# Kernel prologue: first-load order, constant and diagonal load semaphores, buffer-release handshakes, and placement of the gate coefficients

A Trainium2 kernel in raw Bass, reviewed for correctness before it was run.

## The reference

~~~python
import numpy as np
import jax
import jax.numpy as jnp
def _softmax(x, axis=-1):
    return jax.nn.softmax(x, axis=axis)
def _gelu(x):
    return jax.nn.gelu(x, approximate=True)
def _silu(x):
    return jax.nn.silu(x)
def _sigmoid(x):
    return jax.nn.sigmoid(x)
def _layernorm(x, axis=-1, eps=1e-5):
    m = jnp.mean(x, axis=axis, keepdims=True)
    v = jnp.var(x, axis=axis, keepdims=True)
    return (x - m) / jnp.sqrt(v + eps)
def _scatter_add(tgt, idx, src, axis=0):
    return tgt.at[idx].add(src)
def _segment_sum(src, seg, n):
    return jax.ops.segment_sum(src, seg, n)
kernel_name = 'mk_adj_preln_d1_adj_256_38f256'
def setup_inputs(seed: int = 0):
    np.random.seed(seed)
    _w = jnp.asarray
    def _rec_inputs():
        import jax
        import jax.numpy as jnp
        _gk = jax.random.key(seed)
        x = -0.0005207 + 1.001 * jax.random.normal(jax.random.fold_in(_gk, 1), (8192, 256), jnp.float32)
        _w = (1.0 + jnp.arange(8192, dtype=jnp.float32)) ** -0.5
        _w = _w / _w.mean()
        _pij = jnp.clip(0.000488281 * _w[:, None] * _w[None, :], 0.0, 1.0)
        _a = jax.random.uniform(jax.random.fold_in(_gk, 2), (8192, 8192)) < _pij
        _a = jnp.logical_or(_a, jnp.eye(8192, dtype=bool))
        _af = _a.astype(jnp.float32)
        adj = _af
        return x, adj
    x, adj = _rec_inputs()
    def _L0_gnn_setup():
        import jax, jax.numpy as jnp
        import numpy as np
        N = 8192
        F = 256
        NEG_INF = -9000000000000000.0
        ALPHA = 0.2
        THRESH = 1e-06
        key = jax.random.key(seed)
        k1, k2, k3, k4 = jax.random.split(key, 4)
        x = jax.random.normal(k1, (N, F), jnp.float32)
        h0 = jax.random.normal(k2, (N, F), jnp.float32)
        limit = float(np.sqrt(6.0 / (2 * F + 1)) * 1.414)
        a = jax.random.uniform(k3, (2 * F, 1), jnp.float32, -limit, limit)
        temp = jnp.zeros((5,), jnp.float32)
        adj = jax.random.bernoulli(k4, 0.005, (N, N)).astype(jnp.float32)
        adj = jnp.maximum(adj, jnp.eye(N, dtype=jnp.float32))
        return {'x': x, 'h0': h0, 'a': a, 'temp': temp, 'adj': adj, 'l': 1}
    _L0_gnn_all = _L0_gnn_setup()
    _L0_gnn_in = {k: v for k, v in _L0_gnn_all.items() if k in ('h0', 'a', 'temp', )}
    del _L0_gnn_all
    return {
        "x": x,
        "adj": adj,
        "L0_gnn_h0": _L0_gnn_in["h0"],
        "L0_gnn_a": _L0_gnn_in["a"],
        "L0_gnn_temp": _L0_gnn_in["temp"],
    }
def reference(x, adj, L0_gnn_h0, L0_gnn_a, L0_gnn_temp):
    import jax
    import jax.numpy as jnp
    def _L0_gnn_ref(x, h0, a, temp, adj, l):
        import jax, jax.numpy as jnp
        import numpy as np
        N = 8192
        F = 256
        NEG_INF = -9000000000000000.0
        ALPHA = 0.2
        THRESH = 1e-06
        Fdim = x.shape[1]
        feat_1 = x @ a[:Fdim]
        feat_2 = x @ a[Fdim:]
        e = jax.nn.leaky_relu(feat_1 + feat_2.T, ALPHA)
        att = jnp.where(adj > 0, e, NEG_INF)
        U = jax.nn.softmax(att, axis=1)
        P = 0.5 * U
        prop_u = U @ x
        rowsum = jnp.sum(U * P, axis=1)
        coe = jax.nn.sigmoid(temp)
        xi = x * rowsum[:, None]
        feat_odd = prop_u - xi
        feat_even = x + prop_u - xi
        feat = coe[2] * feat_odd + (1.0 - coe[2]) * feat_even
        sgn = jnp.sign(feat)
        mod = jnp.abs(feat)
        mod = jnp.where(mod > THRESH, mod - THRESH, 0.0)
        feat = mod * sgn
        pu = U @ feat
        feat_odd2 = feat - coe[3] * pu
        feat_even2 = pu + feat_odd2 * rowsum[:, None]
        feat_odd2 = coe[0] * feat_odd2 + (1.0 - coe[0]) * h0
        out = coe[1] * feat_even2 + (1.0 - coe[1]) * feat_odd2
        return out
    h = jnp.maximum(_layernorm(x, axis=-1), 0.0)
    x = x + _L0_gnn_ref(h, L0_gnn_h0, L0_gnn_a, L0_gnn_temp, adj, 1)
    return x
_drawn_inputs = setup_inputs
def setup_inputs(seed=0):
    import zlib
    import numpy as np
    out = dict(_drawn_inputs(seed))
    spreads = {'L0_gnn_temp': (0.0, 0.8)}
    factors = {}
    for name, (base, spread) in spreads.items():
        noise = np.random.default_rng([zlib.crc32(name.encode()), seed]).standard_normal(out[name].shape)
        drawn = base * np.exp(spread * noise) if base else spread * noise
        out[name] = jnp.asarray(drawn.astype(out[name].dtype))
    for name, factor in factors.items():
        out[name] = (out[name] * factor).astype(out[name].dtype)
    return out
~~~

## The kernel before

This version passed the check below.

Parts that the change does not touch are left out, as marked.

~~~python
import concourse.bass as bass
from concourse import mybir
from contextlib import ExitStack
fp32 = mybir.dt.float32
i32 = mybir.dt.int32
bf16 = mybir.dt.bfloat16
ALU = mybir.AluOpType
ACT = mybir.ActivationFunctionType
AX = mybir.AxisListType
def adj_preln_kernel(nc, x, adj, h0, a, temp, out):
    N, F = x.shape
    P = 128
    NT = N // P
    AUG = F + 8
    COL_F2, COL_F1 = F, F + 1
    GT = 8
    HALF = N // 2
    NG = NT // GT
    NS = NT - 1
    CW = 1024
    CB = CW // P
    CP = N // CW // 2
    K = 24
    KR = 16
    KL = 16
    HEAD = 8
    KG = 4
    KC0 = KR + 2
    RING = 4
    FW = 512
    NB = N // FW
    EMPTY = float(-2 ** (NB + 8))
    J0 = float(127 * FW - 1)
    OUT = float(2 * N)
    DENSE = 1000.0
    NEG = 9.0e15
    BIG = 2.0 ** 53
    ALPHA = 0.2
    THRESH = 1e-6
    EPS = 1e-5
    ctx = ExitStack()
    with ctx:
        def sb(name, shape, dt=fp32):
            return ctx.enter_context(nc.sbuf_tensor(name, shape, dt))
        def pb(name, shape, dt=fp32):
            return ctx.enter_context(nc.psum_tensor(name, shape, dt))
        def sem(name):
            return ctx.enter_context(nc.semaphore(name))
        haug_d = nc.dram_tensor("haug_d", (N, AUG), fp32).ap()
        feat_d = nc.dram_tensor("feat_d", (N, F), fp32).ap()
        f2_d = nc.dram_tensor("f2_d", (NT, P), fp32).ap()
        f3_d = nc.dram_tensor("f3_d", (3, NT, P), bf16).ap()
        dense_d = nc.dram_tensor("dense_d", (N, F), fp32).ap()
        pt_d = nc.dram_tensor("pt_d", (NT, P, N), fp32).ap()
        sc_d = nc.dram_tensor("sc_d", (P, N), fp32).ap()
# ... lines 56 to 64 left out
        INVZ = sb("INVZ", [P, NT])
        ROWS = sb("ROWS", [P, NT])
        WI = sb("WI", [P, 2 * NT * KR])
        IDX = WI[:, NT * KR:].bitcast(i32).rearrange("p (t k) -> p t k", k=KR)
        JT = sb("JT", [P, NT], i32)
        WGT = WI[:, 0:NT * KR].rearrange("p (t k) -> p t k", k=KR)
        ROWE = sb("ROWE", [P, NT])
        WE = sb("WE", [P, NT])
        SW = sb("SW", [P, NT])
        SELF = sb("SELF", [P, NT])
        SELF2 = sb("SELF2", [P, NT])
        HOLD = sb("HOLD", [P, NT])
        SLOTW = sb("SLOTW", [P, KC0])
        SSELF = sb("SSELF", [P, NT])
        DROP = sb("DROP", [P, NT])
        SDG = sb("SDG", [P, 2, P], bf16)
        PLACE = sb("PLACE", [P, 2 * FW - P], bf16)
        OFFS = sb("OFFS", [1, NT], i32)
        ZQ = sb("ZQ", [P, NT, 2])
        CTL = sb("CTL", [1, NT, 2], i32)
        ARR = sb("ARR", [1, NT], i32)
        kcc = sb("kcc", [1, 2])
        FLG = sb("FLG", [1, NT])
        LIST = sb("LIST", [1, NT], i32)
        COUNT = sb("COUNT", [1, 1], i32)
        R = sb("R", [P, 6 * CW + 2 * CB * AUG + AUG])
        W2 = sb("W2", [P, 2, N])
        X = R[:, 0:2 * GT * F].rearrange("p (u b f) -> p u b f", u=2, b=GT)
        HO = 2 * GT * F
        H = R[:, HO:HO + 2 * GT * AUG].rearrange("p (u b f) -> p u b f", u=2, b=GT)
        SC = R[:, 0:2 * CW].rearrange("p (u c) -> p u c", u=2)
        PC = R[:, 2 * CW:4 * CW].rearrange("p (u c) -> p u c", u=2)
        PT = R[:, 4 * CW:6 * CW].rearrange("p (u c) -> p u c", u=2)
        HB = R[:, 6 * CW:6 * CW + 2 * CB * AUG].rearrange("p (u b f) -> p u b f", u=2, b=CB)
        FB = R[:, 6 * CW:6 * CW + 2 * CB * F].rearrange("p (u b f) -> p u b f", u=2, b=CB)
        EO = 6 * CW + 2 * CB * AUG
        HT = R[:, EO:EO + AUG]
        A = W2[:, 0, :]
        F2B = W2[:, 1, :]
        KS1, KC = KR + 1, KR + 2
        G = R[:, 0:2 * KS1 * AUG].rearrange("p (u k f) -> p u k f", u=2, k=KS1)
        KF = KS1 * F
        W2F = W2[:].rearrange("p u n -> p (u n)")
        RINGS = [(R[:] if v < 2 else W2F)[:, (v % 2) * KF:(v % 2 + 1) * KF].rearrange("p (k f) -> p k f", k=KS1) for v in range(RING)]
        XR, H0R, FR, OR = (W2F[:, 2 * KF + i * RING * F:2 * KF + (i + 1) * RING * F].rearrange("p (v f) -> p v f", v=RING) for i in range(4))
        RWR = W2F[:, 2 * KF + 4 * RING * F:2 * KF + 4 * RING * F + RING * P].rearrange("p (v e) -> p v e", v=RING)
        TR = W2F[:, 2 * KF + 4 * RING * F + RING * P:2 * KF + 4 * RING * F + RING * P + 2 * F].rearrange("p (u f) -> p u f", u=2)
        SG = sb("SG", [P, 2, N], bf16)
        FOLD = sb("FOLD", [P, NB, P], bf16)
        TRI = sb("TRI", [P, P], bf16)
        ONESB = sb("ONESB", [P, P], bf16)
        IOTAE = sb("IOTAE", [P, P])
        IOTA1 = sb("IOTA1", [P, P])
        NEGD = sb("NEGD", [P, KC])
        PIDX = sb("PIDX", [P, 1])
        ABOVE = sb("ABOVE", [P, 1])
        DEG = sb("DEG", [P, 2, 2])
        FOUND = sb("FOUND", [P, K])
        KI = sb("KI", [P, K], i32)
        CI = sb("CI", [P, K], i32)
        KS = sb("KS", [P, K], i32)
        NCODE = sb("NCODE", [P, K], i32)
        CODES = sb("CODES", [P, 2 * K], i32)
        BITS = sb("BITS", [P, 2 * K])
        E9 = sb("E9", [P, 2 * K], i32)
        TWO = sb("TWO", [P, K])
        JK = sb("JK", [P, 2, 2 * K])
        TOPR = sb("TOPR", [P, K])
        ONES_K = sb("ONES_K", [P, K])
        DG = sb("DG", [P, 2, KR, P])
        MASK0 = [WI[:].bitcast(bf16), DG[:, 1].rearrange("p k e -> p (k e)").bitcast(bf16)]
        F2R = DG[:, 0].rearrange("p k e -> p (k e)").bitcast(bf16)
        BIGI = sb("BIGI", [P, P], bf16)
        DOWN = sb("DOWN", [P, FW], bf16)
# ... lines 139 to 141 left out
        SO = 2 * KS1 * AUG
        NSC = 4
        SC0 = [R[:, SO + i * FW:SO + (i + 1) * FW] for i in range(NSC - 1)]
        SCB = R[:, SO:SO + 2 * P].rearrange("p (u e) -> p u e", u=2)
        PTB = R[:, SO + 2 * P:SO + 4 * P].rearrange("p (u e) -> p u e", u=2)
        SQB = R[:, SO + 4 * P:SO + 5 * P]
        RE = sb("RE", [P, 2, P])
        RT = sb("RT", [P, 2, P])
        RW = sb("RW", [P, 2, P])
        AGE = sb("AGE", [P, P])
        ED = sb("ED", [P, K + 2])
        RC = sb("RC", [P, KC], bf16)
        KE = sb("KE", [P, 2])
        VE = sb("VE", [P, 1])
        MASKD = sb("MASKD", [P, 2, KR])
        PENM = sb("PENM", [P, 2, K])
        IDT = sb("IDT", [P, RING], i32)
        IDR = sb("IDR", [P, RING, KR], i32)
        WSR = sb("WSR", [P, RING, KR])
        M24 = sb("M24", [P, K])
        U = sb("U", [P, KR])
        JNKW = sb("JNKW", [P, K])
        JNKV = sb("JNKV", [P, K])
        JNKD = sb("JNKD", [P, KC])
        JNKP = sb("JNKP", [P, KC])
        ZB = sb("ZB", [P, P], bf16)
        IDS = sb("IDS", [P, 2, KR], i32)
        HTS = sb("HTS", [P, 2, AUG])
        FTS = sb("FTS", [P, 2, F])
        SC0 += [FTS[:].rearrange("p u f -> p (u f)")]
        XHO = sb("XHO", [P, 3, 2, F])
        XTS, H0S, OTS = (XHO[:, i] for i in range(3))
        KB = XHO[:, 0:2].rearrange("p a b f -> p a (b f)")
        COLS = XHO[:, 2].rearrange("p a f -> p (a f)")[:, 0:FW // 2].bitcast(bf16)
        HT0 = XHO[:, 2, 1]
        VAL = sb("VAL", [P, K])
        TOP = sb("TOP", [P, K])
        SCR = sb("SCR", [P, 2, K + 1])
        WS = sb("WS", [P, 2, K + 1])
        WQ = sb("WQ", [P, K + 1])
# ... lines 182 to 185 left out
        ONE_R = sb("ONE_R", [1, NT])
# ... lines 187 to 200 left out
        TP = [pb(f"TP{u}", [P, CW]) for u in range(2)]
        ACCS = [pb(f"ACC{u}", [P, 2 * F])[:, 0:F] for u in range(2)]
        ACC = ACCS[0]
        MISC = pb("MISC", [P, 4 * P])
        OWNB = pb("OWNB", [P, 4 * P])
        ACC0 = OWNB[:, 0:F]
        SPW, MOV, SUMS, SPR = MISC[:, 0:K], MISC[:, 32:32 + K], MISC[:, 64:64 + 2 * KC], MISC[:, 112:112 + K + 2]
        BUILD = [TP[u][:, FW:2 * FW] for u in range(2)]
        TURN = TP[1][:, FW:FW + P]
        KP = [TP[u][:, 0:FW] for u in range(2)]
        class Steps:
            def __init__(self, eng, s, base, per):
                self.eng, self.s, self.base, self.per, self.k = eng, s, base, per, 0
            def mark(self, ins):
                self.k += 1
                ins.then_inc(self.s, 1)
            def need(self):
                self.eng.wait_ge(self.s, self.base + self.k)
            def __call__(self, ins):
                self.mark(ins)
                self.need()
            def end(self):
                assert self.k == self.per, self.k
        consts_loaded = sem("consts_loaded")
        ident_made = sem("ident_made")
        exp_made = sem("exp_made")
        x_loaded = [sem(f"x_loaded{u}") for u in range(2)]
        x_free = [sem(f"x_free{u}") for u in range(2)]
        var_ready = sem("var_ready")
        sqrt_made = sem("sqrt_made")
        norm_ready = sem("norm_ready")
        h_made = sem("h_made")
        h_done = [sem(f"h_done{u}") for u in range(2)]
        h_stored = [sem(f"h_stored{u}") for u in range(2)]
        h_free = [sem(f"h_free{u}") for u in range(2)]
        pads_set = sem("pads_set")
        prep_step = sem("prep_step")
        self_step = sem("self_step")
        f2_turned = sem("f2_turned")
        f2_copied = sem("f2_copied")
        f2_stored = sem("f2_stored")
        adj_loaded = [[sem(f"adj_loaded{u}{h}") for h in range(2)] for u in range(2)]
        diag_loaded = sem("diag_loaded")
        tri_set = sem("tri_set")
        fold_set = sem("fold_set")
# ... lines 246 to 253 left out
        def half(h):
            return slice(h * HALF, (h + 1) * HALF)
        def at_least(eng, s, v):
            if not (isinstance(v, int) and v <= 0):
                eng.wait_ge(s, v)
        def load_adj(sp, t, u, h):
            sp.dma_start(W2[:, u, half(h)], adj[(t + 1) * P:(t + 2) * P, half(h)]).then_inc(adj_loaded[u][h], 16)
        def signs(act, t, q, u, h):
            act.wait_ge(adj_loaded[u][h], 16 * q + 16)
            nc.scalar.activation(SG[:, u, half(h)], W2[:, u, half(h)], ACT.Sign, scale=2.0 ** 100,
                                 bias=ABOVE[:], accum_out=DEG[:, u, h:h + 1]).then_inc(sg_ready[u][h], 1)
            if h == 0:
                nc.scalar.mul(SDG[:, u], ident[:], DROP[:, bass.ds(t + 1, 1)]).then_inc(self_ready, 1)
        def fold(pe, t, q, u, b0, b1):
            if b0 == 0:
                at_least(pe, keys_taken[u], q)
                nc.tensor.matmul(KP[u], FOLD[:, 0], COLS[:], start=True, stop=False)
            for b in range(b0, b1):
                if b % (NB // 2) == 0:
                    pe.wait_ge(sg_ready[u][b // (NB // 2)], q + 1)
                nc.tensor.matmul(KP[u], FOLD[:, b], SG[:, u, b * FW:(b + 1) * FW], start=False, stop=False)
            if b1 == NB:
                off = pe.value_load(OFFS[0:1, bass.ds(t + 1, 1)], min_val=0, max_val=FW - P)
                pe.wait_ge(self_ready, t + 1)
                nc.tensor.matmul(KP[u], SDG[:, u], PLACE[:, bass.ds(off, FW)], start=False, stop=True).then_inc(folded, 1)
        x_g = x.rearrange("(g b p) f -> g p b f", b=GT, p=P)
        haug_g = haug_d.rearrange("(g b p) f -> g p b f", b=GT, p=P)
        def prepare_sync(sp):
            sp.dma_start(SELF[:], adj.rearrange("a b -> (a b)")[0:N * N:N + 1].rearrange("(t p) -> p t", p=P), allow_slow_non_contiguous=True).then_inc(diag_loaded, 16)
            sp.dma_start(a_row[:], a.rearrange("f one -> one f").broadcast_to([P, 2 * F])).then_inc(consts_loaded, 16)
            sp.dma_start(temp_b[:], temp.rearrange("(one k) -> one k", one=1).broadcast_to([P, 5])).then_inc(consts_loaded, 16)
            for g in range(NG):
                sp.wait_ge(x_free[g % 2], g // 2 + 1)
                sp.dma_start(X[:, g % 2], x_g[g]).then_inc(x_loaded[g % 2], 16)
                if g in (3, 4):
                    load_adj(sp, 0, 0, g - 3)
                if g == 5:
                    sp.dma_start(W2[:, 1, half(0)], adj[0:P, half(0)]).then_inc(mask_loaded[0], 16)
            sp.dma_start(W2[:, 1, half(1)], adj[0:P, half(1)]).then_inc(mask_loaded[1], 16)
            for h in range(2):
                sp.wait_ge(mask_ready, h + 1)
                load_adj(sp, 1, 1, h)
        def prepare_gpsimd(pool):
            nc.gpsimd.memset(zeros[:], 0.0)
# ... lines 298 to 320 left out
            for b in range(NB):
                nc.gpsimd.memset(DROP[:, b * FW // P:(b + 1) * FW // P], -2.0 ** (b + 1))
            nc.gpsimd.iota(OFFS[:].rearrange("one (g s) -> one g s", s=FW // P), pattern=[[0, NT * P // FW], [-P, FW // P]], base=FW - P, channel_multiplier=0).then_inc(tri_set, 1)
            pool.wait_ge(tri_set, 1)
            nc.gpsimd.memset(NEGD[:, 0:1], 2.0 ** 20)
            nc.gpsimd.memset(SLOTW[:, 0:1], 0.0)
            nc.gpsimd.memset(SLOTW[:, KC - 1:KC], float(2 - KC))
            nc.gpsimd.affine_select(out=TRI[:], in_=TRI[:], compare_op=ALU.is_gt, fill=0.0, base=0,
                                    pattern=[[1, P]], channel_multiplier=-1)
            nc.gpsimd.iota(back[:], pattern=[[-1, NT]], base=NT, channel_multiplier=0, allow_small_or_imprecise_dtypes=True)
            nc.gpsimd.memset(ident[:], 0.0).then_inc(ident_made, 1)
            pool.wait_ge(ident_made, 1)
            nc.gpsimd.affine_select(out=ident[:], in_=ident[:], compare_op=ALU.not_equal, fill=1.0, base=0,
                                    pattern=[[-1, P]], channel_multiplier=1).then_inc(ident_made, 1)
            for u in range(2):
                pool.sem_inc(h_free[u], 1)
            with pool.Fori(0, NG // 2) as q:
                for u in range(2):
                    pool.wait_ge(h_done[u], q + 1)
                    pool.dma_start(haug_g[bass.ds(2 * q + u, 1)].rearrange("g p b f -> (g p) b f"), H[:, u]).then_inc(h_stored[u], 16)
                for u in range(2):
                    pool.wait_ge(h_stored[u], 16 * q + 16)
                    pool.sem_inc(h_free[u], 1)
        def prepare_scalar(act):
            act.wait_ge(consts_loaded, 32)
            nc.scalar.activation(coe[:], temp_b[:], ACT.Exp, scale=-1.0).then_inc(exp_made, 1)
            for u in range(2):
                act.sem_inc(x_free[u], 1)
            for g in range(NG):
                u = g % 2
                act.wait_ge(var_ready, g + 1)
                nc.scalar.activation(sm[:, u, 1], sm[:, u, 0], ACT.Sqrt).then_inc(sqrt_made, 1)
                act.wait_ge(norm_ready, g + 1)
                act.wait_ge(h_free[u], g // 2 + 1)
                for b in range(GT):
                    ins = nc.scalar.activation(H[:, u, b, 0:F], X[:, u, b], ACT.Relu,
                                               bias=sm[:, u, 5, b:b + 1], scale=sm[:, u, 4, b:b + 1])
                ins.then_inc(h_made, 1)
                act.drain().then_inc(x_free[u], 1)
                if g == 4:
                    act.wait_ge(tri_set, 1)
                    act.wait_ge(drop_set, 1)
                if g in (4, 5):
                    signs(act, 0, 0, 0, g - 4)
                if g >= 6:
                    act.wait_ge(mask_loaded[g - 6], 16)
                    nc.scalar.activation(MASK0[g - 6], W2[:, 1, half(g - 6)], ACT.Sign, scale=2.0 ** 100, bias=ABOVE[:]).then_inc(mask_ready, 1)
        def prepare_tensor(pe):
            pe.wait_ge(ident_made, 2)
            pe.wait_ge(tri_set, 1)
            pe.wait_ge(fold_set, 1)
            fold(pe, 0, 0, 0, 0, NB)
        def prepare_vector(dve):
            step = Steps(dve, prep_step, 0, 4 + 10 * NG)
            def stats(g):
                u = g % 2
                dve.wait_ge(x_loaded[u], 16 * (g // 2) + 16)
                for b in range(GT):
                    ins = nc.vector.bn_stats(st[:, b, :], X[:, u, b])
                step(ins)
                nc.vector.tensor_tensor(mv[:, 0], st[:, :, 1], st[:, :, 4], ALU.add)
                nc.vector.tensor_tensor(mv[:, 1], st[:, :, 1], st[:, :, 4], ALU.subtract)
                step(nc.vector.tensor_tensor(mv[:, 2], st[:, :, 2], st[:, :, 5], ALU.add))
# ... lines 384 to 387 left out
            def norm(g):
                u = g % 2
                dve.wait_ge(sqrt_made, g + 1)
                step(nc.vector.reciprocal(sm[:, u, 2], sm[:, u, 1]))
                step(nc.vector.tensor_tensor(sm[:, u, 3], sm[:, u, 2], sm[:, u, 0], ALU.mult))
                step(nc.vector.tensor_tensor(sm[:, u, 2], sm[:, u, 3], sm[:, u, 1], ALU.add))
                step(nc.vector.reciprocal(sm[:, u, 3], sm[:, u, 2]))
                step(nc.vector.tensor_scalar_mul(sm[:, u, 4], sm[:, u, 3], 2.0))
                nc.vector.scalar_tensor_tensor(sm[:, u, 5], mv[:, 0], -0.5, sm[:, u, 4], ALU.mult,
                                               ALU.mult).then_inc(norm_ready, 1)
            def dots(g, b0, b1):
# ... lines 399 to 403 left out
                for b in range(b0, b1):
                    for k, (col, w) in enumerate(((COL_F1, a_row[:, 0:F]), (COL_F2, a_row[:, F:2 * F]))):
                        ins = nc.vector.scalar_tensor_tensor(jnk[:, 2 * (b - b0) + k], H[:, u, b, 0:F], 1.0, w, ALU.mult, ALU.mult,
                                                             accum_out=H[:, u, b, col:col + 1])
# ... lines 408 to 413 left out
            dve.wait_ge(pads_set, 1)
            stats(0)
            dve.wait_ge(ident_made, 2)
            for b in range(NB):
                nc.vector.tensor_scalar_mul(FOLD[:, b], ident[:], float(2 ** (b + 8)))
            nc.vector.tensor_scalar_mul(COLS[:], KB[:, 0], 2.0 ** -8)
            nc.vector.tensor_scalar_mul(BIGI[:], ident[:], BIG)
            nc.vector.tensor_scalar_mul(PLACE[:, FW - P:FW], ident[:], 2.0 ** 8).then_inc(fold_set, 1)
            norm(0)
            dve.wait_ge(exp_made, 1)
            step(nc.vector.tensor_scalar_add(one_m[:], coe[:], 1.0))
            step(nc.vector.reciprocal(coe[:], one_m[:]))
            step(nc.vector.tensor_scalar(one_m[:], coe[:], -1.0, 1.0, ALU.mult, ALU.add))
            nc.vector.tensor_tensor(one_c0[:, 0:1], one_m[:, 1:2], coe[:, 0:1], ALU.mult)
            step(nc.vector.tensor_tensor(one_c0[:, 1:2], one_m[:, 1:2], one_m[:, 0:1], ALU.mult))
            for g in range(NG):
                if g + 1 < NG:
                    stats(g + 1)
                dots(g, 0, GT // 2)
                if g + 1 < NG:
                    norm(g + 1)
                dots(g, GT // 2, GT)
                if g == 0:
                    own = Steps(dve, self_step, 0, 2)
                    dve.wait_ge(diag_loaded, 16)
                    own(nc.vector.tensor_scalar(SELF[:], SELF[:], 0.0, None, ALU.is_gt))
                    own(nc.vector.tensor_scalar(SELF2[:], SELF[:], 2 * NEG, -NEG, ALU.mult, ALU.add))
                    nc.vector.tensor_tensor(DROP[:], DROP[:], SELF[:], ALU.mult).then_inc(drop_set, 1)
                    own.end()
            step.end()
            dve.wait_ge(h_done[1], NG // 2)
            step = Steps(dve, self_step, 2, 4)
            step(nc.vector.tensor_tensor(SSELF[:], F1[:], F2[:], ALU.add))
            step(nc.vector.scalar_tensor_tensor(SSELF[:], SSELF[:], ALPHA, SSELF[:], ALU.mult, ALU.max))
            step(nc.vector.tensor_tensor(SSELF[:], SSELF[:], SELF2[:], ALU.min))
            nc.vector.tensor_scalar(HOLD[:], SELF[:], -1.0, 1.0, ALU.mult, ALU.add)
            step(nc.vector.tensor_scalar(SELF2[:], SELF[:], 2.0, float(-N), ALU.mult, ALU.add))
            step.end()
        def feat_steps(step, acc, hrow, invz, rows, coef, t, ft):
            step(nc.vector.tensor_tensor(coef, one_m[:, 2:3], rows, ALU.subtract))
            step(nc.vector.tensor_scalar(t, hrow, coef, None, ALU.mult))
            step(nc.vector.scalar_tensor_tensor(t, acc, invz, t, ALU.mult, ALU.add))
# ... lines 456 to 473 left out
        NCH = N // FW
# ... lines 475 to 517 left out
        def gather_slots(pool, t, g, ids, table, w, arrived, **limit):
            slots = slots_of(pool, t)
            def one(k):
                with pool.If(slots > k + 1):
                    pool.indirect_dma_start(out=g[:, k, 0:w], out_offset=None, in_=table,
                                            in_offset=bass.IndirectOffsetOnAxis(ap=ids[:, k:k + 1], axis=0),
                                            **limit).then_inc(arrived, 16)
            def some(k):
                for i in range(k, k + KG):
                    one(i)
                if k + KG < KR:
                    with pool.If(slots > k + KG + 1):
# ... lines 530 to 551 left out
        def diagonals(act, t, u, weights, begun, done):
            slots = slots_of(act, t)
            def one(k):
                nc.scalar.mul(DG[:, u, k], ident[:], weights[:, k:k + 1])
            first_slots(act, slots, one)
            act.drain().then_inc(begun, 1)
            other_slots(act, slots, one)
            act.drain().then_inc(done, 1)
        def first_products(pe, slots, u, g):
# ... lines 561 to 565 left out
        with nc.Block() as block:
            @block.sync
            def _(sp):
                prepare_sync(sp)
                def body(t, q, u, live):
                    if isinstance(t, int) and t == NS - 2:
                        for h in range(2):
                            sp.wait_ge(sg_ready[1][h], NS // 2)
                        sp.wait_ge(f2_stored, 32)
                        sp.dma_start(F2B, f2_d.rearrange("t p -> (t p)").rearrange("(one n) -> one n", one=1).broadcast_to([P, N])).then_inc(f2b_loaded, 16)
                    if live(2):
                        ts, qs, us = earlier(t, q, u, 2)
                        if isinstance(ts, int) and ts == 1:
                            sp.wait_ge(prod_ready, 3)
                        else:
                            at_least(sp, feat_made, ts - 1)
                        sp.dma_start(HTS[:, us], haug_d[bass.ds(ts * P + P, P), :]).then_inc(own_h_loaded[us], 16)
                    if 0 <= t < NT if isinstance(t, int) else True:
                        at_least(sp, turned0, t - 1)
                        sp.dma_start(SCB[:, u], sc_d[:, bass.ds(t * P, P)]).then_inc(scb_loaded[u], 16)
                    if 0 <= t - 3 < NT if isinstance(t, int) else True:
# ... lines 587 to 592 left out
                    if live(-4):
                        for h in range(2):
                            sp.wait_ge(sg_ready[u][h], q + 2)
                            sp.dma_start(W2[:, u, half(h)], adj[bass.ds(t * P + 5 * P, P), half(h)]).then_inc(adj_loaded[u][h], 16)
                sp.wait_ge(f2_copied, 1)
                sp.dma_start(f2_d, f2t[:]).then_inc(f2_stored, 16)
# ... lines 599 to 612 left out
                for u in range(2):
                    sp.wait_ge(h_stored[u], 16 * (NG // 2))
                sp.dma_start(HT0, haug_d[0:P, 0:F]).then_inc(ht0_loaded, 16)
                sp.dma_start(HTS[:, 1], haug_d[0:P, :]).then_inc(own_h_loaded[1], 16)
# ... lines 617 to 634 left out
            def _(act):
# ... lines 636 to 654 left out
                def weigh0(j, n, w):
                    act.wait_ge(scb_loaded[w], 16 * n + 16)
                    nc.scalar.activation(SCB[:, w], SCB[:, w], ACT.Exp, bias=M0[:, 17:18], accum_out=ZB0[:, bass.ds(j, 1)]).then_inc(sq0_made, 1)
                    act.wait_ge(sq0_made, 2 * j + 1)
                    nc.scalar.activation(SQB, SCB[:, w], ACT.Square, accum_out=QB0[:, bass.ds(j, 1)]).then_inc(sq0_made, 1)
# ... lines 660 to 710 left out
            def _(pe):
# ... lines 712 to 765 left out
                for u in range(2):
                    pe.wait_ge(h_done[u], NG // 2)
                nc.tensor.transpose(BUILD[0][0:NT, 0:P], F2[:], ident[:]).then_inc(f2_turned, 1)
                nc.tensor.matmul(ACC0, ZB[:], COLS[:, 0:F], start=True, stop=False)
# ... lines 770 to 786 left out
            def _(dve):
                prepare_vector(dve)
                IOTAK = IOTAE[:, 0:K]
                ts, tt, stt = nc.vector.tensor_scalar, nc.vector.tensor_tensor, nc.vector.scalar_tensor_tensor
                mx, swap = nc.vector.max, nc.vector.match_replace
                def body(t, q, u, live):
# ... lines 793 to 797 left out
                    A_ = Steps(dve, s1_step, t * 33 if kk > 16 else t * 29 + 4 * HEAD, per)
                    B_, C_ = (Steps(dve, s_, t_ * n_, n_) for s_, t_, n_ in ((s2_step, tb, 4), (s3_step, tc, 7)))
# ... lines 800 to 852 left out
                    if on_c:
                        dve.wait_ge(sums_ready, tc + 1)
                        C_.mark(nc.vector.reciprocal(invz, s[:, 2:3]))
                    if on:
                        A_.need()
# ... lines 858 to 868 left out
                    if on_c:
                        C_.need()
                        C_.mark(stt(coef, q_z, -0.5, one_m[:, 2:3], ALU.mult, ALU.add))
                    if on:
                        A_.need()
# ... lines 874 to 881 left out
                    if on:
                        A_.need()
                        tt(TWO[:, 0:kk], E9[:, kk:2 * kk], E9[:, 0:kk], ALU.is_lt)
                        A_.mark(tt(JK[:, 0, 0:2 * kk].rearrange("p (e k) -> p e k", e=2), E9[:, 0:2 * kk].rearrange("p (e k) -> p e k", e=2),
                                   CI[:, 0:kk].rearrange("p (e k) -> p e k", e=1).broadcast_to([P, 2, kk]), ALU.add))
                    if on:
                        A_.need()
# ... lines 889 to 908 left out
                    if on_c:
                        C_.need()
                        at_least(dve, feat_kept[uc], 16 * qc)
                        C_.mark(ts(FTS[:, uc], T0[:], -THRESH, THRESH, ALU.max, ALU.min))
                    if on:
# ... lines 914 to 918 left out
                    if on:
# ... lines 920 to 941 left out
                        A_.need()
                        dve.sem_inc(ctl_ready, 1)
                        A_.mark(ts(AGE[:], IOTAE[:], pre, None, ALU.is_ge))
                        A_.mark(tt(end, pre, left, ALU.add))
                        A_.mark(tt(ED[:, K + 1:K + 2], pre, D, ALU.subtract))
                        A_.need()
                        stt(RE[:, u], IOTAE[:], end, AGE[:], ALU.is_lt, ALU.mult).then_inc(edges_ready, 1)
                        A_.mark(stt(kcc[:, u:u + 1], D[0:1], 1.0, kcc[:, u:u + 1], ALU.add, ALU.add))
                        ts(MASKD[:, u], IOTAE[:, 0:KR], D, None, ALU.is_lt)
# ... lines 951 to 957 left out
                        ts(IDT[:, u:u + 1], VE[:], OUT, None, ALU.add).then_inc(tail_ready, 1)
                        if on_b:
                            dve.wait_ge(rw_ready, tb + 1)
                        ts(RT[:, u], IOTA1[:], ROWE[:, col], None, ALU.is_equal)
                        A_.end()
                    if on_b:
                        B_.end()
                    if on_c:
                        C_.end()
                top0 = Steps(dve, self_step, 6, 2)
                def split_f2():
                    dve.wait_ge(f2_copied, 1)
                    nc.vector.tensor_copy(f3t[:, 0], f2t[:]).then_inc(f3_made, 1)
                    dve.wait_ge(f3_made, 1)
                    tt(f2r[:], f2t[:], f3t[:, 0], ALU.subtract).then_inc(f3_made, 1)
                    dve.wait_ge(f3_made, 2)
                    nc.vector.tensor_copy(f3t[:, 1], f2r[:]).then_inc(f3_made, 1)
                    dve.wait_ge(f3_made, 3)
                    tt(f3t[:, 2], f2r[:], f3t[:, 1], ALU.subtract).then_inc(f3_made, 1)
                split_f2()
                def leak0(c0, c1):
                    for c in range(c0, c1):
                        dve.wait_ge(sc_made, c + 1)
                        stt(SC0[c % NSC], SC0[c % NSC], ALPHA, SC0[c % NSC], ALU.mult, ALU.max).then_inc(sc_leaky, 1)
                        dve.wait_ge(sc_leaky, 2 * c + 1)
                        nc.vector.reduce_max(M0[:, c:c + 1], SC0[c % NSC], AX.X).then_inc(sc_leaky, 1)
                    if c1 == NCH:
                        dve.wait_ge(sc_leaky, 2 * NCH)
                        top0(nc.vector.reduce_max(M0[:, 16:17], M0[:, 0:NCH], AX.X))
                        top0.mark(nc.vector.tensor_scalar_mul(M0[:, 17:18], M0[:, 16:17], -1.0))
                        top0.need()
                        dve.sem_inc(top0_ready, 1)
                for t in range(HEAD):
                    body(t, t // 2, t % 2, lambda l: 0 <= t - l < NS)
# ... lines 992 to 997 left out
                for t in range(NS - 1, NS + 3):
                    body(t, t // 2, t % 2, lambda l: 0 <= t - l < NS)
                step = Steps(dve, s3_step, NS * 7, 11 + 2 * (NT // 8) + NT // RING)
                dve.wait_ge(lists_kept, NS)
                dve.wait_ge(sq0_made, 2 * NT)
                step.mark(nc.vector.reduce_sum(ZQ[:, 0, 0:1], ZB0[:], AX.X))
                step(nc.vector.reduce_sum(ZQ[:, 0, 1:2], QB0[:], AX.X))
                nc.vector.reciprocal(INVZ[:], ZQ[:, :, 0])
                step(ts(lkey[:, 1], CTL[:, :, 0], 16.0, None, ALU.mult))
                step(tt(ROWS[:], ZQ[:, :, 1], INVZ[:], ALU.mult))
# ... lines 1008 to 1024 left out
                ts(LIST[:], lkey[:, 0], float(NT - 1), None, ALU.min)
                step.end()
        a_loaded = sem("a_loaded")
        ht_loaded = sem("ht_loaded")
# ... lines 1029 to 1062 left out
        SGD = SG[:, 0, 0:2 * CW].rearrange("p (u c) -> p u c", u=2)
        SQJ = SG[:, 1, 0:2 * CW].rearrange("p (u c) -> p u c", u=2)
        def chunk(buf, c2, u):
            return buf[:, bass.ds((2 * c2 + u) * CW, CW)]
        def ahead(eng, n, begin, end):
            begin(0, 0)
            with eng.Fori(0, CP - 1) as c2:
                begin(c2, 1)
                end(c2, 0)
                begin(c2 + 1, 0)
                end(c2, 1)
            begin(CP - 1, 1)
            end(CP - 1, 0)
            end(CP - 1, 1)
        with nc.Block() as block:
            @block.sync
            def _(sp):
                def body(n):
                    d = tile_of(sp, n)
                    sp.wait_ge(a_free, n + 1)
                    for c in range(2 * CP):
                        sp.dma_start(A[:, c * CW:(c + 1) * CW], adj[bass.ds(d * P, P), c * CW:(c + 1) * CW]).then_inc(a_loaded, 16)
                    sp.wait_ge(feat_free, n + 1)
                    sp.dma_start(HT, haug_d[bass.ds(d * P, P), :]).then_inc(ht_loaded, 16)
# ... lines 1087 to 1092 left out
            def _(act):
                act.wait_ge(f2b_loaded, 16)
                act.sem_inc(a_free, 1)
                def body(n):
                    d = tile_of(act, n)
                    for c2 in range(CP):
                        for u in range(2):
                            act.wait_ge(att_step, 2 * (n * CP + c2) + u + 1)
                            act.wait_ge(a_loaded, 2 * CP * (16 * n + 16))
                            nc.scalar.activation(SGD[:, u], chunk(A, c2, u), ACT.Sign, scale=2.0 ** 100, bias=ABOVE[:]).then_inc(sgn_ready, 1)
                    act.wait_ge(max_ready, n + 1)
                    def score(c2, u):
                        nc.scalar.activation(SC[:, u], chunk(A, c2, u), ACT.Identity, bias=F1[:, bass.ds(d, 1)]).then_inc(sc_ready, 1)
                    def weigh(c2, u):
                        cc = n * CP + c2
                        act.wait_ge(tp_done[u], cc + 1)
                        act.wait_ge(lr_ready, 2 * cc + u + 1)
                        nc.scalar.activation(PC[:, u], SC[:, u], ACT.Exp,
                                             bias=dsm[:, 1:2], accum_out=Zc[:, bass.ds(2 * c2 + u, 1)]).then_inc(pc_ready, 1)
                        act.wait_ge(pc_ready, 2 * cc + u + 1)
# ... lines 1113 to 1118 left out
            def _(dve):
                dve.wait_ge(f2b_loaded, 16)
                for u in range(2):
                    dve.sem_inc(att_step, 1)
                    dve.sem_inc(pt_free[u], 1)
                    dve.sem_inc(pt_ready[u], 1)
                dve.sem_inc(acc_free, 1)
                dve.sem_inc(feat_free, 1)
                def body(n):
# ... lines 1128 to 1186 left out
            def _(pe):
# ... lines 1188 to 1190 left out
                def body(n):
# ... lines 1192 to 1207 left out
                    ahead(pe, n, turn, multiply)
                    nc.tensor.matmul(ACC, zeros[:], a_row[:, 0:F], start=False, stop=True).then_inc(acc_ready, 1)
                each_dense(pe, body)
        def out_steps(step, acc, xr, fr, h0r, invz, rows, s, t, o, products=None):
# ... lines 1212 to 1220 left out
        SGF = SG[:].rearrange("p u w -> p (u w)").bitcast(fp32)
# ... lines 1222 to 1225 left out
        OWN = 2 * KF + 4 * RING * F + RING * P + 2 * F
        PTR = W2F[:, OWN:OWN + RING * P].rearrange("p (v e) -> p v e", v=RING)
# ... lines 1228 to 1262 left out
        with nc.Block() as block:
# ... lines 1264 to 1323 left out
            def _(pe):
# ... lines 1325 to 1334 left out
                def dense(n):
                    pe.wait_ge(acc2_free, n + 1)
                    nc.tensor.matmul(ACC2, zeros[:], a_row[:, 0:F], start=True, stop=False)
                    with pe.Fori(0, CP) as c2:
                        for u in range(2):
# ... lines 1340 to 1343 left out
                            ins.then_inc(p2_used[u], 1)
                    nc.tensor.matmul(ACC2, zeros[:], a_row[:, 0:F], start=False, stop=True).then_inc(acc2_ready, 1)
                for u in range(2):
                    pe.sem_inc(p2_used[u], 1)
# ... lines 1348 to 1350 left out
                ring_turns(pe, body, 0, 0)
                nc.tensor.matmul(ACC3, zeros[:], a_row[:, 0:F], start=False, stop=True).then_inc(own_done, 1)
            @block.vector
            def _(dve):
# ... lines 1355 to 1410 left out
_INS = ['x', 'adj', 'L0_gnn_h0', 'L0_gnn_a', 'L0_gnn_temp']
_OUTS = [((8192, 256), 'float32')]
def kernel(**inputs):
# ... lines 1414 to 1419 left out
    for name in _INS:
        v = _np.ascontiguousarray(inputs[name])
        arrays[f"in_{name}_dram"] = v
        args.append(nc.dram_tensor(f"in_{name}_dram", v.shape, _mybir.dt.from_np(v.dtype), kind="ExternalInput").ap())
    for i, (shape, dtype) in enumerate(_OUTS):
        dt = _mybir.dt.from_np(_np.dtype(dtype))
        args.append(nc.dram_tensor(f"out_{i}_dram", shape, dt, kind="ExternalOutput").ap())
# ... lines 1427 to 1430 left out
~~~

## The change

The change shortens the start of the kernel by issuing the first two `x` groups at once, with the constant rows and the adjacency diagonal queued behind them. The shared constant semaphore is split into `row_loaded` and `temp_loaded`, so the dot products wait only for `a_row`. The primed `x_free` credits and the relayed `h_free` credits are replaced by waits on the real events, with Scalar waiting directly for `h_stored`. The sigmoid gate arithmetic leaves the layer-norm prologue and runs in `gates()` after `split_f2()`, before any tile body needs it.

~~~diff
--- before.py
+++ after.py
@@ -220,9 +220,10 @@
                 self.mark(ins)
                 self.need()
             def end(self):
                 assert self.k == self.per, self.k
-        consts_loaded = sem("consts_loaded")
+        row_loaded = sem("row_loaded")
+        temp_loaded = sem("temp_loaded")
         ident_made = sem("ident_made")
         exp_made = sem("exp_made")
         x_loaded = [sem(f"x_loaded{u}") for u in range(2)]
         x_free = [sem(f"x_free{u}") for u in range(2)]
@@ -231,9 +232,8 @@
         norm_ready = sem("norm_ready")
         h_made = sem("h_made")
         h_done = [sem(f"h_done{u}") for u in range(2)]
         h_stored = [sem(f"h_stored{u}") for u in range(2)]
-        h_free = [sem(f"h_free{u}") for u in range(2)]
         pads_set = sem("pads_set")
         prep_step = sem("prep_step")
         self_step = sem("self_step")
         f2_turned = sem("f2_turned")
@@ -278,14 +278,15 @@
                 nc.tensor.matmul(KP[u], SDG[:, u], PLACE[:, bass.ds(off, FW)], start=False, stop=True).then_inc(folded, 1)
         x_g = x.rearrange("(g b p) f -> g p b f", b=GT, p=P)
         haug_g = haug_d.rearrange("(g b p) f -> g p b f", b=GT, p=P)
         def prepare_sync(sp):
-            sp.dma_start(SELF[:], adj.rearrange("a b -> (a b)")[0:N * N:N + 1].rearrange("(t p) -> p t", p=P), allow_slow_non_contiguous=True).then_inc(diag_loaded, 16)
-            sp.dma_start(a_row[:], a.rearrange("f one -> one f").broadcast_to([P, 2 * F])).then_inc(consts_loaded, 16)
-            sp.dma_start(temp_b[:], temp.rearrange("(one k) -> one k", one=1).broadcast_to([P, 5])).then_inc(consts_loaded, 16)
             for g in range(NG):
-                sp.wait_ge(x_free[g % 2], g // 2 + 1)
+                at_least(sp, x_free[g % 2], g // 2)
                 sp.dma_start(X[:, g % 2], x_g[g]).then_inc(x_loaded[g % 2], 16)
+                if g == 1:
+                    sp.dma_start(a_row[:], a.rearrange("f one -> one f").broadcast_to([P, 2 * F])).then_inc(row_loaded, 16)
+                    sp.dma_start(temp_b[:], temp.rearrange("(one k) -> one k", one=1).broadcast_to([P, 5])).then_inc(temp_loaded, 16)
+                    sp.dma_start(SELF[:], adj.rearrange("a b -> (a b)")[0:N * N:N + 1].rearrange("(t p) -> p t", p=P), allow_slow_non_contiguous=True).then_inc(diag_loaded, 16)
                 if g in (3, 4):
                     load_adj(sp, 0, 0, g - 3)
                 if g == 5:
                     sp.dma_start(W2[:, 1, half(0)], adj[0:P, half(0)]).then_inc(mask_loaded[0], 16)
@@ -331,28 +332,21 @@
             nc.gpsimd.memset(ident[:], 0.0).then_inc(ident_made, 1)
             pool.wait_ge(ident_made, 1)
             nc.gpsimd.affine_select(out=ident[:], in_=ident[:], compare_op=ALU.not_equal, fill=1.0, base=0,
                                     pattern=[[-1, P]], channel_multiplier=1).then_inc(ident_made, 1)
-            for u in range(2):
-                pool.sem_inc(h_free[u], 1)
             with pool.Fori(0, NG // 2) as q:
                 for u in range(2):
                     pool.wait_ge(h_done[u], q + 1)
                     pool.dma_start(haug_g[bass.ds(2 * q + u, 1)].rearrange("g p b f -> (g p) b f"), H[:, u]).then_inc(h_stored[u], 16)
-                for u in range(2):
-                    pool.wait_ge(h_stored[u], 16 * q + 16)
-                    pool.sem_inc(h_free[u], 1)
+            for u in range(2):
+                pool.wait_ge(h_stored[u], 16 * (NG // 2))
         def prepare_scalar(act):
-            act.wait_ge(consts_loaded, 32)
-            nc.scalar.activation(coe[:], temp_b[:], ACT.Exp, scale=-1.0).then_inc(exp_made, 1)
-            for u in range(2):
-                act.sem_inc(x_free[u], 1)
             for g in range(NG):
                 u = g % 2
                 act.wait_ge(var_ready, g + 1)
                 nc.scalar.activation(sm[:, u, 1], sm[:, u, 0], ACT.Sqrt).then_inc(sqrt_made, 1)
                 act.wait_ge(norm_ready, g + 1)
-                act.wait_ge(h_free[u], g // 2 + 1)
+                at_least(act, h_stored[u], 16 * (g // 2))
                 for b in range(GT):
                     ins = nc.scalar.activation(H[:, u, b, 0:F], X[:, u, b], ACT.Relu,
                                                bias=sm[:, u, 5, b:b + 1], scale=sm[:, u, 4, b:b + 1])
                 ins.then_inc(h_made, 1)
@@ -364,15 +358,17 @@
                     signs(act, 0, 0, 0, g - 4)
                 if g >= 6:
                     act.wait_ge(mask_loaded[g - 6], 16)
                     nc.scalar.activation(MASK0[g - 6], W2[:, 1, half(g - 6)], ACT.Sign, scale=2.0 ** 100, bias=ABOVE[:]).then_inc(mask_ready, 1)
+            act.wait_ge(temp_loaded, 16)
+            nc.scalar.activation(coe[:], temp_b[:], ACT.Exp, scale=-1.0).then_inc(exp_made, 1)
         def prepare_tensor(pe):
             pe.wait_ge(ident_made, 2)
             pe.wait_ge(tri_set, 1)
             pe.wait_ge(fold_set, 1)
             fold(pe, 0, 0, 0, 0, NB)
         def prepare_vector(dve):
-            step = Steps(dve, prep_step, 0, 4 + 10 * NG)
+            step = Steps(dve, prep_step, 0, 10 * NG)
             def stats(g):
                 u = g % 2
                 dve.wait_ge(x_loaded[u], 16 * (g // 2) + 16)
                 for b in range(GT):
@@ -419,22 +415,17 @@
             nc.vector.tensor_scalar_mul(COLS[:], KB[:, 0], 2.0 ** -8)
             nc.vector.tensor_scalar_mul(BIGI[:], ident[:], BIG)
             nc.vector.tensor_scalar_mul(PLACE[:, FW - P:FW], ident[:], 2.0 ** 8).then_inc(fold_set, 1)
             norm(0)
-            dve.wait_ge(exp_made, 1)
-            step(nc.vector.tensor_scalar_add(one_m[:], coe[:], 1.0))
-            step(nc.vector.reciprocal(coe[:], one_m[:]))
-            step(nc.vector.tensor_scalar(one_m[:], coe[:], -1.0, 1.0, ALU.mult, ALU.add))
-            nc.vector.tensor_tensor(one_c0[:, 0:1], one_m[:, 1:2], coe[:, 0:1], ALU.mult)
-            step(nc.vector.tensor_tensor(one_c0[:, 1:2], one_m[:, 1:2], one_m[:, 0:1], ALU.mult))
+            dve.wait_ge(row_loaded, 16)
             for g in range(NG):
                 if g + 1 < NG:
                     stats(g + 1)
                 dots(g, 0, GT // 2)
                 if g + 1 < NG:
                     norm(g + 1)
                 dots(g, GT // 2, GT)
-                if g == 0:
+                if g == 2:
                     own = Steps(dve, self_step, 0, 2)
                     dve.wait_ge(diag_loaded, 16)
                     own(nc.vector.tensor_scalar(SELF[:], SELF[:], 0.0, None, ALU.is_gt))
                     own(nc.vector.tensor_scalar(SELF2[:], SELF[:], 2 * NEG, -NEG, ALU.mult, ALU.add))
@@ -963,9 +954,18 @@
                     if on_b:
                         B_.end()
                     if on_c:
                         C_.end()
-                top0 = Steps(dve, self_step, 6, 2)
+                top0 = Steps(dve, self_step, 10, 2)
+                def gates():
+                    step = Steps(dve, self_step, 6, 4)
+                    dve.wait_ge(exp_made, 1)
+                    step(nc.vector.tensor_scalar_add(one_m[:], coe[:], 1.0))
+                    step(nc.vector.reciprocal(coe[:], one_m[:]))
+                    step(nc.vector.tensor_scalar(one_m[:], coe[:], -1.0, 1.0, ALU.mult, ALU.add))
+                    nc.vector.tensor_tensor(one_c0[:, 0:1], one_m[:, 1:2], coe[:, 0:1], ALU.mult)
+                    step(nc.vector.tensor_tensor(one_c0[:, 1:2], one_m[:, 1:2], one_m[:, 0:1], ALU.mult))
+                    step.end()
                 def split_f2():
                     dve.wait_ge(f2_copied, 1)
                     nc.vector.tensor_copy(f3t[:, 0], f2t[:]).then_inc(f3_made, 1)
                     dve.wait_ge(f3_made, 1)
@@ -974,8 +974,9 @@
                     nc.vector.tensor_copy(f3t[:, 1], f2r[:]).then_inc(f3_made, 1)
                     dve.wait_ge(f3_made, 3)
                     tt(f3t[:, 2], f2r[:], f3t[:, 1], ALU.subtract).then_inc(f3_made, 1)
                 split_f2()
+                gates()
                 def leak0(c0, c1):
                     for c in range(c0, c1):
                         dve.wait_ge(sc_made, c + 1)
                         stt(SC0[c % NSC], SC0[c % NSC], ALPHA, SC0[c % NSC], ALU.mult, ALU.max).then_inc(sc_leaky, 1)
~~~

## The check

The check is the build for the chip, then a run in the instruction-level simulator with its race detector on. The run must end, and the outputs must be finite and agree with the reference within bounds. The ways it can end:

A. it passes
B. a data race: two accesses to the same memory (SBUF, PSUM or DRAM) that nothing orders, a PSUM bank conflict among them
C. a semaphore race: a wait that different increments can meet, or an increment or clear that is not ordered with a wait and can change what the wait sees
D. deadlock or hang: instructions wait on each other for ever, whether the build finds the cycle, the simulator stops, or the run times out
E. NaN or inf turns up in an output or on the way
F. wrong values: finite, but they differ from the reference by more than the check allows
G. a read of memory that was never written or still holds another tile's data, or an access out of bounds
H. the build refuses the kernel: no space, an operand or instruction that the hardware rules do not allow, or a check of the builder such as low-precision accumulation
I. the chip stops the program with an error

## The review, before the run

**X buffers.** With N=8192, NG is 8 and each half of `X` is loaded four times. The first two loads need no credit. For g=2..7 Sync runs `at_least(sp, x_free[g % 2], g // 2)`, with thresholds 1,1,2,2,3,3. Scalar adds one per group with `act.drain().then_inc(x_free[u], 1)`. The old code primed one credit and waited one higher, so the order is the same. Vector's `bn_stats` reads precede `norm_ready`, which Scalar awaits before the drain. One load per `x_loaded[u]` is in flight.

**H buffers.** Scalar rewrites `H[:, u]` after `at_least(act, h_stored[u], 16 * (g // 2))`, thresholds 0,0,16,16,32,32,48,48. Store q on half u needs `h_done[u] >= q + 1`. That comes from Vector's dots, which read the relu output Scalar wrote after waiting for store q-1. Two stores therefore never share one semaphore in flight, even though the loop no longer waits. Vector's writes to the F1/F2 columns follow Scalar's wait through the same dots. Pool still waits for 64 on both halves before it gathers from `haug_d` or reuses `R` as `G`. Sync's existing wait of `16 * (NG // 2)` is unaffected.

**Constants.** `a_row` is read by `dots`, now behind `dve.wait_ge(row_loaded, 16)`. PE's later use of `a_row` follows through `h_done`. `temp_b` is read once, behind `act.wait_ge(temp_loaded, 16)`. Each new semaphore has one DMA.

**Diagonal.** The `SELF` DMA is issued after x group 1 with no credit needed, and Vector waits `diag_loaded` at g=2. Scalar needs `drop_set` at g=4, after its relu and drain. Vector reaches the `DROP` multiply at the end of iteration 2. That requires `sqrt_made` 4 and `h_made` 3, both produced before Scalar's g=4 wait. `adj_loaded[0][0]` is requested at Sync's g=3 and `[0][1]` at g=4, which need only `x_free` 1 and 2. No cycle appears.

**Gate coefficients.** The removed prologue block held four `step(...)` calls, and `4 + 10 * NG` became `10 * NG`. `self_step` takes 2 from `own`, 4 from the `SSELF` block (total 6), 4 from `gates()` at base 6, then 2 from `top0` at base 10. The bases match execution order, because `gates()` runs before `leak0` can reach `top0`. Scalar's Exp follows only prologue work and never waits for `gates()`, so `exp_made` cannot hang. The C stage's `one_m[:, 2:3]` read in `body` is on the same engine, after the last gate step has been waited for.

**Lost incidental waits.** The old gate steps also separated `norm(0)` from `stats(1)`. `norm(0)` ends with an unwaited read of `mv[:, 0]`. `stats(1)` first issues eight `bn_stats` and waits on the last through `step(ins)`, so the earlier Vector read is complete before `mv` is rewritten.

**Other checks.** `DROP` is memset before `ident_made` reaches 2, and Vector waits for that. `X` was never ordered against Pool's memsets before, so the earlier load exposes nothing new there. Three semaphores go and two arrive, so there is no pressure on the count. The formulas and dtypes are unchanged. `coe` is written by Exp before the reciprocal overwrites it, ordered by `exp_made`.

**Least trust.** The place to doubt is the omitted code. It could hold another user of `consts_loaded` or `h_free`, a wait for the fifth `x_free` credit, another base on `self_step` or `prep_step`, or a non-Vector reader of `one_m` in the middle block. The visible design argues against these. `top0_ready` publishes the maximum separately, and the visible feature arithmetic that uses the coefficients is on Vector.

Chances: A 89%, B 4%, C 2%, D 2%, E 0.5%, F 0.5%, G 0.5%, H 1%, I 0.5%.

Forecast: A

## The result

The version passed the check. It also gave the right result on a Trainium2 chip.

## An earlier try

An earlier version of this change failed with a data race:

~~~text
RaceCondition: Single-core race (core 0)
READ(haug_d) without proper synchronization with prior op WRITE(haug_d) that updates h_stored1 to 64, but this READ only waited on h_stored1 >= 48. Both are SDMA packets (numbered per (queue, engine) ring, over the whole run, in the order their producers registered them): prior is packets on SWDGE queue 0 (qPoolDynamic) engines 0,1,2,3,4,5,6,7,8,9,10,11,12,13,14,15 (#7 on engine 0); current is packet #8 on SWDGE queue 0 (qPoolDynamic) engine 0: one is a single packet on engine 0 and the other is sprayed over several engines, of which that one is not known to move, alone, the bytes both touch,  [cut]
Prior Instruction I-1383 :  PL DMACopy out=[dt.float32@haug_d_set:R[Pool_tmp_1381][[264, 128], [33792, 8], [1, 264]], R64[Pool_bcreg1_lo:Pool_bcreg1_hi]] in=[dt.float32@R_set+6208:[[10632, 128], [264, 8], [1, 264]], R64[Pool_bcreg1_lo:Pool_bcreg1_hi]] queue=qPoolDynamic mode=Copy oob_is_err=True cce_op=AluOpType.bypass single_packet=False ant_dge_precooked=False  update:S[h_stored1]+=16
[cut]
~~~

From that version to this one:

~~~diff
--- before.py
+++ after.py
@@ -331,18 +331,20 @@
             nc.gpsimd.iota(back[:], pattern=[[-1, NT]], base=NT, channel_multiplier=0, allow_small_or_imprecise_dtypes=True)
             nc.gpsimd.memset(ident[:], 0.0).then_inc(ident_made, 1)
             pool.wait_ge(ident_made, 1)
             nc.gpsimd.affine_select(out=ident[:], in_=ident[:], compare_op=ALU.not_equal, fill=1.0, base=0,
                                     pattern=[[-1, P]], channel_multiplier=1).then_inc(ident_made, 1)
             with pool.Fori(0, NG // 2) as q:
                 for u in range(2):
                     pool.wait_ge(h_done[u], q + 1)
                     pool.dma_start(haug_g[bass.ds(2 * q + u, 1)].rearrange("g p b f -> (g p) b f"), H[:, u]).then_inc(h_stored[u], 16)
+            for u in range(2):
+                pool.wait_ge(h_stored[u], 16 * (NG // 2))
         def prepare_scalar(act):
             for g in range(NG):
                 u = g % 2
                 act.wait_ge(var_ready, g + 1)
                 nc.scalar.activation(sm[:, u, 1], sm[:, u, 0], ACT.Sqrt).then_inc(sqrt_made, 1)
                 act.wait_ge(norm_ready, g + 1)
                 at_least(act, h_stored[u], 16 * (g // 2))
                 for b in range(GT):
                     ins = nc.scalar.activation(H[:, u, b, 0:F], X[:, u, b], ACT.Relu,
~~~

## Why

**The store of `H` into `haug_d`.** This place is decided by a run. The earlier try differed from this version only by the two lines after Pool's loop: `for u in range(2):` and `pool.wait_ge(h_stored[u], 16 * (NG // 2))`. Without them the detector reported a race on `haug_d`: the writer "updates h_stored1 to 64", and the reader "only waited on h_stored1 >= 48".

Both numbers follow from the code. The store's source is `R_set+6208`. `H` starts in `R` at HO = 2·8·256 = 4096, and its second half lies 8·264 = 2112 further on, at 6208, so the store is one of `H[:, 1]`. Each half is stored four times, so 64 is the store with q = 3, group 7. Scalar's last wait on that half is `at_least(act, h_stored[u], 16 * (g // 2))` at g = 7, which is 48. Pool learns of those 48 through `h_done[1]`, and nothing told it of the fourth store.

The old loop ended each trip with `pool.wait_ge(h_stored[u], 16 * q + 16)`, which is 64 on the last trip. That wait fed the `h_free` relay and also protected every later Pool read of `haug_d`. Dropping the relay dropped the protection, and the two lines after the loop restore it.

The report places the reader on Pool's queue too. Being on one queue did not order the pair. The Trainium skill's page "DMA: Bandwidth & Descriptors" says the same: descriptors on one queue may start in order, yet a later read can still miss an earlier write, so the issuer must wait for the full completion count.

The same wait also covers `R`: `G` spans elements 0 to 8976, which includes all of `H` (4096 to 8320).

**Stores inside the loop.** Store q+1 of a half waits `h_done[u] >= q + 2`. Vector reaches that count only after Scalar's relu, which waited for store q. So two stores never fill one semaphore together.

**`x_free`.** The priming increments and one unit of each threshold went together, since `at_least` skips zero. Keeping the priming with the new thresholds would have let Sync overwrite a half of `X` one release early (not run).

**The diagonal block at g = 2.** Scalar waits for `drop_set` in its group 4, after that group's Sqrt. In Vector's order the block comes before `stats(4)`, so it is done in time. At `g == 4` it would stand behind `norm(5)`, which waits for `sqrt_made` 6. Scalar raises that only in group 5, behind its `drop_set` wait, so the two would block each other (not run).

**The gates.** Exp now follows all eight groups on Scalar. Had `dve.wait_ge(exp_made, 1)` stayed ahead of Vector's group loop, Vector would have waited before `stats(1)` while Scalar waited in group 1 for `var_ready` 2 (not run). In `gates()`, after `split_f2()`, Scalar's prologue no longer needs anything behind that wait.

**Step bases.** `self_step` runs 2, then 4, then 4 from base 6, then `top0` from base 10. With `top0` left at 6 its waits would be met by the gate increments, and `end()` checks only the count, not the base (not run).

**Not settled.** The reading instruction's own line is cut, so that it is a gather is inferred. The printed part of the earlier report names only `h_stored1`. By count, Pool knew only 48 for `h_stored0` as well (Scalar at g = 6), but no run shows that half alone. No timings are shown.

## On a chip

This version also gave the right result on a Trainium2 chip. A right result on a chip does not by itself show that every needed wait is there: the page "DMA: Bandwidth & Descriptors" says that engines finish a transfer independently and only the full count shows that all data has landed, so a missing wait could still give right values on some runs. What the earlier try would have done on a chip is not run.

## The review in hindsight

The forecast was right. The deciding step was "Pool still waits for 64 on both halves before it gathers from `haug_d` or reuses `R` as `G`". The earlier try failed exactly where that wait was absent, with Pool's knowledge stopping at 48.

The thresholds the review listed for Scalar, "0,0,16,16,32,32,48,48", already contain that 48. They show that the in-loop chain covers every store except the last of each half. Its argument that two stores never share one semaphore in flight fits the report as well, since 48 is the count that chain delivers to Pool.

The checks of the step bases, the gate order and the diagonal block agree with the pass, and no real flaw shows in them.

## What to carry to other kernels

When a relay of credits is replaced by direct waits, list everything the relaying engine did after its own wait, because that wait may also have guarded its later reads. Count the last trip apart: a consumer that waits before each reuse of a buffer learns of every store from that buffer but the final one, so something else has to cover the final one (here the waits after Pool's loop) before anyone reads the result or reuses the buffer's memory. Sharing one DMA queue does not cover a read of what the store wrote.
